# Transformer block: gated feed-forward, causal rotary attention, second gated feed-forward

A Trainium2 kernel in raw Bass, and a series of changes to it. Each change is traced through the code, then its result is given.

The kernel runs three blocks in turn: a gated feed-forward layer with the query, key and value projections, then attention, then a second gated feed-forward layer. Attention goes through 16 quads of four heads. For each quad a first pass of `NO` = 52 items (48 score pieces and 4 transposing "turns") finds the negated row maxima, which the sync queue copies into rows 96 and 97 of `qst`, so that the `keyed` matmuls subtract them before the exponential. In slot q the tensor engine mixes the `keyed` and `values` matmuls of quad q with first-pass items of quad q + 1, `SHARE[i]` of them per key block, while the last turn of quad q itself is issued at the start of its own slot. Counted semaphores order everything: `score_ready` and `max_ready` number the first-pass items, and `negmax_loaded`, `prob_ready`, `pv_ready`, `att_ready`, `att_stored` and `sums_loaded` tie the other engines and the DMA transfers together.

## The inputs

The reference program's inputs, by name, type and shape:

~~~text
L0_attn_x: float32 [4, 1024, 256]
L0_attn_Wq: float32 [256, 256]
L0_attn_bq: float32 [256]
L0_attn_Wk: float32 [256, 256]
L0_attn_bk: float32 [256]
L0_attn_Wv: float32 [256, 256]
L0_attn_bv: float32 [256]
L0_attn_Wo: float32 [256, 256]
L0_attn_bo: float32 [256]
L0_ffn_W1: float32 [1024, 256]
L0_ffn_W2: float32 [256, 1024]
L0_ffn_W3: float32 [1024, 256]
~~~

## The kernel

This version passes the check below. Parts that the changes do not touch are left out, as marked.

~~~python
from contextlib import ExitStack
import numpy as np
import concourse.bass as bass
from concourse import mybir
F32 = mybir.dt.float32
F32R = mybir.dt.float32r
I32 = mybir.dt.int32
ALU = mybir.AluOpType
ACT = mybir.ActivationFunctionType
AX = mybir.AxisListType
P = 128
B, S, D = 4, 1024, 256
HID = 1024
NH = 16
DH = D // NH
TOK = B * S
CH = 512
NC = TOK // CH
TPC = CH // P
KD = D // P
NHT = HID // P
EPS = 1e-5
QUADS = B * NH // 4
NB = S // P
NEG = -1e38
SCALE = float(DH) ** -0.5
def later(value):
    return not isinstance(value, int) or value > 0
def build_program(nc, x, w1t, w3t, w2t, wqkvo, bqk, bvo, cos_t, sin_t, hadamard, identity, causal, out):
    with ExitStack() as ctx:
        def sb(name, shape, dt=F32, scope=ctx):
            return scope.enter_context(nc.sbuf_tensor(name, shape, dt))
        def sem(name):
            return ctx.enter_context(nc.semaphore(name))
        dve_passed, pool_passed = sem("dve_passed"), sem("pool_passed")
        qk_d = nc.dram_tensor("qk_scratch", [2, 2, NC, D, CH], F32, kind="Internal").ap()
        v_d = nc.dram_tensor("v_scratch", [TOK, NH * 32], F32, kind="Internal").ap()
        x1_d = nc.dram_tensor("x1_scratch", [TOK, D], F32, kind="Internal").ap()
        att_d = nc.dram_tensor("att_scratch", [NC, D, CH], F32, kind="Internal").ap()
        rec_d = nc.dram_tensor("rec_scratch", [QUADS, 4, S], F32, kind="Internal").ap()
        head_d = nc.dram_tensor("head_scratch", [2, 2, S], F32, kind="Internal").ap()
# ... lines 42 to 54 left out
        ps = ctx.enter_context(nc.psum_tensor("ps", [P, 8, CH], F32))
        GATE, LIN, YB, TB = (0, 1), (2, 3), 4, 6
# ... lines 57 to 95 left out
        def ln_rstd(pool, f, n, seed_done, newton_done, rstd_done):
            pool.wait_ge(seed_done, 3 * n + 3)
            done = 11 * n
            for step in range(3):
                last = step == 2
                if step:
                    pool.wait_ge(newton_done, done)
# ... lines 103 to 108 left out
                pool.wait_ge(newton_done, done + 3)
                pool.tensor_tensor(f.rstd[:], f.rstd[:], f.newt[:], ALU.mult).then_inc(rstd_done if last else newton_done, 1)
                done = done + 4
        def ln_scale(dve, dst, src, f, n, rstd_done, done):
# ... lines 113 to 122 left out
        def pe_up(pe, f, n, hts, banks_free=None):
            for ht in hts:
                g, r = n * NHT + ht, ht % 2
                if ht == 0:
                    pe.wait_ge(xh_ready, KD * n + KD)
                    pe.wait_ge(xl_ready, KD * n + KD)
                    if banks_free is not None and later(banks_free[1]):
                        pe.wait_ge(*banks_free)
                for w_h, w_l, bank, freed, done in ((w1_h, w1_l, GATE[r], silu_ready, gate_ready),
# ... lines 132 to 140 left out
        def pe_down(pe, f, n, tiles):
            for j in tiles:
                dst = ps[:, YB + j // 2, (j % 2) * D:(j % 2 + 1) * D]
                if j % 2 == 0 and later(2 * n - 1 + j // 2):
                    pe.wait_ge(xo_ready, 2 * n - 1 + j // 2)
                for ht in range(NHT):
# ... lines 147 to 164 left out
        def act_hidden_high(act, f, n, ht):
            g, r = n * NHT + ht, ht % 2
            act.wait_ge(hid_ready, g + 1)
            if ht == 0 and later(TPC * n):
                act.wait_ge(y_ready, TPC * n)
            act.activation(f.hh[:, ht, :], f.hid[:, r, :], ACT.Identity).then_inc(hh_ready, 1)
# ... lines 171 to 209 left out
        def rows(dram, c):
            return dram[bass.ts(c, CH), :].rearrange("(j p) d -> p j d", p=P)
# ... lines 212 to 228 left out
        NPJ = 2 * KD
        PIECE_BANK = (GATE[0], LIN[0], GATE[1], LIN[1])
# ... lines 231 to 235 left out
            ffn_buffers(f1, scope, 1)
            cos_s, sin_s = sb("cos_s", [P, CH], F32, scope), sb("sin_s", [P, CH], F32, scope)
            with ExitStack() as weights:
                w1_raw = sb("w1_raw", [P, KD, HID], F32, weights)
                w3_raw = sb("w3_raw", [P, KD, HID], F32, weights)
                fa, fb = sb("fa", [P, NHT, D], F32, weights), sb("fb", [P, NHT, D], F32, weights)
                w2x_h, w2x_l = sb("w2x_h", [P, NHT, D], F32R, weights), sb("w2x_l", [P, NHT, D], F32R, weights)
                wp_raw = sb("wp_raw", [P, 4, KD, D], F32, weights)
                had_raw, had = sb("had_raw", [P, P], F32, weights), sb("had", [P, P], F32R, weights)
            vaug = sb("vaug", [P, TPC, NH, 32], F32, scope)
            x1n = sb("x1n", [P, TPC, D], F32, scope)
            x1h, x1l = sb("x1h", [P, KD, CH], F32R, scope), sb("x1l", [P, KD, CH], F32R, scope)
            qb = sb("qb", [P, 2, CH], F32, scope)
            swap = sb("swap", [P, 2, CH], F32, scope)
            qcos = sb("qcos", [P, 2, CH], F32, scope)
            rope = sb("rope", [P, 2, CH], F32, scope)
            rope_h, rope_l = sb("rope_h", [P, NPJ, CH], F32R, scope), sb("rope_l", [P, NPJ, CH], F32R, scope)
        q_loaded = [sem(f"q_loaded{a}") for a in range(3)]
        k_loaded = [sem(f"k_loaded{a}") for a in range(3)]
        vq_loaded = [sem(f"vq_loaded{a}") for a in range(3)]
        causal_loaded = sem("causal_loaded")
        clear_ready, ones_made, head_rows_stored = sem("clear_ready"), sem("ones_made"), sem("head_rows_stored")
        score_ready, max_ready, row_max_ready = sem("score_ready"), sem("max_ready"), sem("row_max_ready")
        negmax_loaded = [sem(f"negmax_loaded{r}") for r in range(2)]
        keyed_ready, prob_ready, masked_ready = sem("keyed_ready"), sem("prob_ready"), sem("masked_ready")
        pv_ready, att_ready, att_stored = sem("pv_ready"), sem("att_ready"), sem("att_stored")
        sums_loaded, rec_ready, rec_stored = sem("sums_loaded"), sem("rec_ready"), sem("rec_stored")
        KEYED, SCORE, ATT = 0, 3, 6
        STEPS = 4 * NB
        PIECES = []
        for i in range(NB):
            w = P * (i + 1)
            if w <= CH:
                PIECES.append((i, 0, w, max(w, 256), True))
            else:
                first = 384 if w == 640 else CH
                PIECES.append((i, 0, first, first, False))
                PIECES.append((i, first, w - first, max(w - first, 256), True))
        NP = len(PIECES)
        PER_HEAD = NP + 1
        ORDER = []
        for h in range(4):
            for k in range(NP):
                ORDER.append(("piece", h, k))
                if h and k == 2:
                    ORDER.append(("turn", h - 1, 0))
        ORDER.append(("turn", 3, 0))
        NO = len(ORDER)
        SHARE = (7, 8, 8, 7, 7, 5, 5, 4)
        STEP_PIECES = [(2 if S - (k // 4) * P > CH else 1) for k in range(STEPS)]
        PIECE_AT = [sum(STEP_PIECES[:k]) for k in range(STEPS + 1)]
        NK = PIECE_AT[STEPS]
        TURN_AT = [ORDER.index(("turn", h, 0)) for h in range(4)]
        qst, kst, vq = [None] * 3, [None] * 3, [None] * 3
        with ExitStack() as scope:
            def queries(a):
                qst[a] = [sb(f"qst{a}{g}", [P, S], F32R, scope) for g in range(2)]
            def keys(a):
                kst[a] = [sb(f"kst{a}{h}", [P, S], F32R, scope) for h in range(4)]
            def value_rows(a):
                vq[a] = sb(f"vq{a}", [P, NB, 4, 32], F32, scope)
            queries(1), keys(1), value_rows(1), value_rows(2)
            queries(0), keys(0), value_rows(0)
            queries(2), keys(2)
            prob = sb("prob", [P, 8, S], F32, scope)
        rec_loaded, att_loaded, bias_ready, norm_ready = sem("rec_loaded"), sem("att_loaded"), sem("bias_ready"), sem("norm_ready")
        ah_ready, al_ready, wo_ready, x2_ready = sem("ah_ready"), sem("al_ready"), sem("wo_ready"), sem("x2_ready")
        with ExitStack() as scope:
            input_buffers(f3, scope, 3)
            attn = sb("attn", [P, KD, CH], F32, scope)
            inv = sb("inv", [P, KD, CH], F32, scope)
# ... lines 307 to 322 left out
            def project_attention(pe, c, bank=TB):
                pe.wait_ge(ah_ready, KD * c + KD)
                pe.wait_ge(al_ready, KD * c + KD)
                for j in range(TPC):
                    dst, cols = ps[:, bank + j // 2, (j % 2) * D:(j % 2 + 1) * D], slice(j * P, (j + 1) * P)
                    for k in range(KD):
                        pe.matmul(dst, ah[:, k, cols], wp_h[:, 3, k, :], start=(k == 0), stop=False)
                        pe.matmul(dst, ah[:, k, cols], wp_l[:, 3, k, :], start=False, stop=False)
                        ins = pe.matmul(dst, al[:, k, cols], wp_h[:, 3, k, :], start=False, stop=(k == KD - 1))
                    ins.then_inc(wo_ready, 1)
# ... lines 333 to 335 left out
            def act_split(act, c):
                for k in range(KD):
                    act.wait_ge(norm_ready, KD * c + k + 1)
                    if k == 0 and later(TPC * c):
                        act.wait_ge(wo_ready, TPC * c)
                    act.activation(ah[:, k, :], attn[:, k, :], ACT.Identity).then_inc(ah_ready, 1)
# ... lines 342 to 366 left out
            def store_rec(sp, q):
                sp.wait_ge(rec_ready, q + 1)
                sp.dma_start(rec_d[q, :, :].rearrange("h (p n) -> (h p) n", n=32), rec[:])\
                  .then_inc(rec_stored, 16)
            def reciprocal(dve, q):
                dve.wait_ge(sums_loaded, 16 * 8 * (q + 1))
                if later(q):
                    dve.wait_ge(rec_stored, 16 * q)
                dve.reciprocal(rec[:], sums[:]).then_inc(rec_ready, 1)
            def clear_keys(pool, a, heads=range(4)):
                for h in heads:
                    if 4 * a + h:
                        pool.wait_ge(clear_ready, 4 * a + h)
                    pool.memset(kst[a][h][:].bitcast(F32), 0.0).then_inc(clear_ready, 1)
            def load_head_rows(sp, a):
                if a == 0:
                    sp.wait_ge(head_rows_stored, 16 * 4)
                sp.wait_ge(clear_ready, 4 * (a + 1))
                for h in range(4):
                    sp.dma_start(kst[a][h][96:98, :].bitcast(F32), head_d[h % 2]).then_inc(k_loaded[a], 16)
            def load_quad(sp, q, a):
                b, u = q // 4, q % 4
                if later(q - 2):
                    sp.wait_ge(pv_ready, NB * (q - 2))
                for part, row in ((0, 0), (1, 32), (0, 64)):
                    for g in range(2):
                        sp.dma_start(qst[a][g][row:row + 32, :].bitcast(F32).rearrange("r (u t) -> r u t", u=2),
                                     qk_d[part, 0, bass.ds(2 * b, 2), bass.ds(64 * u + 32 * g, 32), :]
                                     .rearrange("u r t -> r u t")).then_inc(q_loaded[a], 16)
                for part, row in ((0, 0), (0, 32), (1, 64)):
                    for h in range(4):
                        r = row + DH * (h % 2)
                        sp.dma_start(kst[a][h][r:r + DH, :].bitcast(F32).rearrange("r (u t) -> r u t", u=2),
                                     qk_d[part, 1, bass.ds(2 * b, 2), bass.ds(64 * u + DH * h, DH), :]
                                     .rearrange("u r t -> r u t")).then_inc(k_loaded[a], 16)
                sp.dma_start(vq[a][:].rearrange("p n h d -> p n (h d)"),
                             v_d[bass.ts(b, S), bass.ts(u, P)].rearrange("(n p) f -> p n f", p=P))\
                  .then_inc(vq_loaded[a], 16)
            def load_negmax(sp, q, a, heads):
                for h in heads:
                    sp.wait_ge(max_ready, NO * q + TURN_AT[h] + 1)
                    sp.dma_start(qst[a][h // 2][96 + h % 2:97 + h % 2, :].bitcast(F32),
                                 negmax[:, h % 2, :].bitcast(F32)).then_inc(negmax_loaded[h % 2], 16)
            def pe_first_pass(pe, q, a, j, n):
                kind, h, k = ORDER[n]
                s, bank = NO * q + n, SCORE + (NO * a + n) % 3
                if n == 0:
                    pe.wait_ge(q_loaded[a], 16 * 6 * (j + 1))
                    pe.wait_ge(k_loaded[a], 16 * (12 * (j + 1) + 4))
                if later(s - 2):
                    pe.wait_ge(max_ready, s - 2)
                if kind == "piece":
                    i, t0, _, cols, _ = PIECES[k]
                    pe.matmul(ps[:, bank, 0:cols], qst[a][h // 2][0:96, i * P:(i + 1) * P],
                              kst[a][h][0:96, t0:t0 + cols], start=True, stop=True).then_inc(score_ready, 1)
                else:
                    pe.wait_ge(row_max_ready, 4 * q + h + 1)
                    pe.transpose(ps[0:NB, bank, 0:P], part_max[:, h % 2, 0:NB], ident[:]).then_inc(score_ready, 1)
            def dve_first_pass(dve, q, a, n):
                kind, h, k = ORDER[n]
                ring = (NO * a + n) % 3
                s, bank, m = NO * q + n, SCORE + ring, part_max[:, h % 2, :]
                dve.wait_ge(score_ready, s + 1)
                if kind == "turn":
                    if later(2 * q + h // 2):
                        dve.wait_ge(negmax_loaded[h % 2], 16 * (2 * q + h // 2))
                    dve.tensor_scalar(negmax[:, h % 2, :], ps[0:NB, bank, 0:P], -1.0, None, ALU.mult)\
                       .then_inc(max_ready, 1)
                    return
                i, _, keys, _, diagonal = PIECES[k]
                to = m[:, i:i + 1] if i < 4 or not diagonal else m[:, 4 + i:5 + i]
                if diagonal:
                    dve.sem_inc(dve_passed)
                    dve.tensor_tensor_reduce(junk[:, ring, 0:keys], ps[:, bank, 0:keys], causal_s[:, CH - keys:CH],
                                             1.0, -3e38, ALU.add, ALU.max, to).then_inc(max_ready, 1)
                else:
                    dve.tensor_reduce(to, ps[:, bank, 0:keys], AX.X, ALU.max).then_inc(max_ready, 1)
                if k == NP - 1:
                    dve.wait_ge(max_ready, s + 1)
                    dve.tensor_tensor(m[:, 4:8], m[:, 4:8], m[:, 8:12], ALU.max).then_inc(row_max_ready, 1)
            with nc.Block() as block:
                @block.sync
                def _(sp):
# ... lines 450 to 489 left out
                    load_x(1)
                    store_x1(0)
                    def steady(c):
                        load_x(c + 1)
                        load_tables(c - 1)
                        store_projections(c - 1)
                        store_x1(c)
                    steady(1)
                    with sp.Fori(2, NC - 1) as c:
                        steady(c)
                    load_tables(NC - 2)
                    store_projections(NC - 2)
                    store_x1(NC - 1)
                    load_tables(NC - 1)
                    for j in range(NPJ):
                        sp.wait_ge(rope_h_stored[j], 16 * (NC - 1))
                        sp.wait_ge(rope_l_stored[j], 16 * (NC - 1))
                    sp.wait_ge(v_stored, 16 * (NC - 1))
                    for a in range(2):
                        load_head_rows(sp, a)
                        load_quad(sp, a, a)
                    store_projections(NC - 1)
                    load_negmax(sp, 0, 0, range(3))
                    for j in range(NPJ):
                        sp.wait_ge(rope_h_stored[j], 16 * NC)
                        sp.wait_ge(rope_l_stored[j], 16 * NC)
                    sp.wait_ge(v_stored, 16 * NC)
                    sp.wait_ge(xo_stored, 16 * NC)
                @block.tensor
                def _(pe):
                    def transpose_x(c):
                        pe.wait_ge(xn_ready, c + 1)
                        if later(TPC * (c - 1)):
                            pe.wait_ge(v_kept, TPC * (c - 1))
                        pe_transpose(pe, f1.xn, xT_ready)
                    def transpose_x1(c):
                        pe.wait_ge(x1n_ready, c + 1)
                        pe_transpose(pe, x1n, x1T_ready)
                    def project(c, silu_before, hid_before):
                        pe.wait_ge(x1h_ready, KD * c + KD)
                        pe.wait_ge(x1l_ready, KD * c + KD)
                        for j in range(NPJ):
                            which, e = j // KD, j % KD
                            bank, cols = PIECE_BANK[j], slice(e * P, (e + 1) * P)
                            if j % 2 == 0:
# ... lines 535 to 570 left out
                        pe_up(pe, f1, c, range(6), banks_free=(qb_ready, NPJ * (c - 1)))
                        transpose_x1(c - 1)
                        pe_up(pe, f1, c, (6, 7))
                        project(c - 1, NHT * c + NHT, NHT * c + NHT)
                    def down(c):
                        pe_down(pe, f1, c, (0, 1, 2))
                        transpose_x(c + 1)
                        pe_down(pe, f1, c, (3,))
                    pe.wait_ge(wp_h_ready, 1)
                    pe.wait_ge(wp_l_ready, 1)
                    steady(1)
                    down(1)
                    with pe.Fori(2, NC - 1) as c:
                        steady(c)
                        down(c)
                    steady(NC - 1)
                    pe_down(pe, f1, NC - 1, range(TPC))
                    pe.wait_ge(v_kept, TPC * (NC - 1))
                    transpose_x1(NC - 1)
                    pe.wait_ge(qb_ready, NPJ * (NC - 1))
                    project(NC - 1, NHT * NC, NHT * NC)
                    pe.wait_ge(qb_ready, NPJ * NC)
                    for n in range(NO - 1):
                        pe_first_pass(pe, 0, 0, 0, n)
                @block.scalar
                def _(act):
                    def biased(c, j):
                        m, r = NPJ * c + j, j % 2
                        act.wait_ge(proj_ready, m + 1)
                        if later(m - 1):
                            act.wait_ge(swap_ready, m - 1)
                            act.wait_ge(cos_ready, m - 1)
                        act.activation(qb[:, r, :], ps[:, PIECE_BANK[j], :], ACT.Identity,
                                       bias=bqk_s[:, j // KD, j % KD:j % KD + 1]).then_inc(qb_ready, 1)
                    def rope_high(c, j):
                        m, r = NPJ * c + j, j % 2
                        act.wait_ge(rope_ready, m + 1)
                        if later(16 * c):
                            act.wait_ge(rope_h_stored[j], 16 * c)
                        act.activation(rope_h[:, j, :], rope[:, r, :], ACT.Identity).then_inc(rope_h_ready, 1)
                    def projections(c):
                        biased(c, 0)
                        for j in range(1, NPJ):
                            biased(c, j)
                            rope_high(c, j - 1)
                        rope_high(c, NPJ - 1)
# ... lines 617 to 648 left out
                def _(dve):
# ... lines 650 to 681 left out
                    def projections(c):
# ... lines 683 to 687 left out
                        for j in range(TPC):
                            dve.wait_ge(v_ready, TPC * c + (j // 2) * 2 + 2)
                            if j == 0 and later(16 * c):
                                dve.wait_ge(v_stored, 16 * c)
                            dve.tensor_tensor(vaug[:, j, :, 0:DH],
# ... lines 693 to 738 left out
                    norm_mid(0)
                    def steady(c, last):
                        dve_hidden(dve, f1, c, range(2))
                        scale_mid(c - 1)
                        dve_hidden(dve, f1, c, (2,))
                        if not last:
                            norm_in(c + 1)
                        dve_hidden(dve, f1, c, (3,))
                        if not last:
                            scale_in(c + 1)
                        dve_hidden(dve, f1, c, (4, 5))
                        dve_x_low(dve, x1l, x1h, c - 1, x1h_ready, x1l_ready)
                        dve_hidden(dve, f1, c, (6, 7))
                        projections(c - 1)
                        if not last:
                            dve_x_low(dve, f1.xl, f1.xh, c + 1, xh_ready, xl_ready)
                        dve_residual(dve, f1, c, 16 * c)
                        if not last:
                            dve_keep_residual(dve, f1, c + 1)
                        norm_mid(c)
                    steady(1, False)
                    with dve.Fori(2, NC - 1) as c:
                        steady(c, False)
                    steady(NC - 1, True)
                    scale_mid(NC - 1)
                    dve_x_low(dve, x1l, x1h, NC - 1, x1h_ready, x1l_ready)
                    projections(NC - 1)
                    dve.wait_ge(causal_loaded, 16)
                    dve.wait_ge(head_rows_stored, 16 * 4)
                    for n in range(NO - 1):
                        dve_first_pass(dve, 0, 0, n)
                @block.gpsimd
                def _(pool):
                    def times_cos(c, j):
                        m, r = NPJ * c + j, j % 2
                        if j == 0:
                            pool.wait_ge(table_loaded, 32 * c + 32)
                        pool.wait_ge(qb_ready, m + 1)
                        if later(m - 1):
                            pool.wait_ge(rope_ready, m - 1)
                        pool.tensor_tensor(qcos[:, r, :], qb[:, r, :], cos_s[:], ALU.mult).then_inc(cos_ready, 1)
                    def rope_low(c, j):
                        m, r = NPJ * c + j, j % 2
                        pool.wait_ge(rope_h_ready, m + 1)
                        if later(16 * c):
                            pool.wait_ge(rope_l_stored[j], 16 * c)
                        pool.tensor_tensor(rope_l[:, j, :], rope[:, r, :], rope_h[:, j, :].bitcast(F32), ALU.subtract)\
                            .then_inc(rope_l_ready, 1)
                    def projections(c):
                        times_cos(c, 0)
                        for j in range(1, NPJ):
                            times_cos(c, j)
                            rope_low(c, j - 1)
                        rope_low(c, NPJ - 1)
                    ln_rstd(pool, f1, 0, seed_ready, newton_step, rstd_ready)
                    pool_hidden_low(pool, f1, 0, range(4))
                    ln_rstd(pool, f1, 1, seed_ready, newton_step, rstd_ready)
                    pool_hidden_low(pool, f1, 0, range(4, NHT))
                    pool.wait_ge(wp_h_ready, 1)
                    pool.tensor_tensor(wp_l[:], wp_raw[:], wp_h[:].bitcast(F32), ALU.subtract).then_inc(wp_l_ready, 1)
                    ln_rstd(pool, mid, 0, mid_seed, mid_newton, mid_rstd)
                    def steady(c, last):
                        pool_hidden_low(pool, f1, c, range(3))
                        if not last:
                            ln_rstd(pool, f1, c + 1, seed_ready, newton_step, rstd_ready)
                        pool_hidden_low(pool, f1, c, range(3, NHT))
                        projections(c - 1)
                        if last:
                            pool.wait_ge(xo_ready, 2 * NC)
                            clear_keys(pool, 0, (0, 1))
                            pool.wait_ge(clear_ready, 2)
                        ln_rstd(pool, mid, c, mid_seed, mid_newton, mid_rstd)
                    steady(1, False)
                    with pool.Fori(2, NC - 1) as c:
                        steady(c, False)
                    steady(NC - 1, True)
                    clear_keys(pool, 0, (2, 3))
                    clear_keys(pool, 1)
                    pool.wait_ge(clear_ready, 4 * 2)
                    projections(NC - 1)
            with nc.Block() as block:
                @block.sync
                def _(sp):
                    def store_att(q, half):
                        b, u = q // 4, q % 4
                        sp.wait_ge(att_ready, 2 * q + half + 1)
                        for h in range(4):
                            sp.dma_start(att_d[2 * b + half, bass.ds(64 * u + DH * h, DH), :],
                                         att[32 * h:32 * h + DH, half, :]).then_inc(att_stored, 16)
                            sp.dma_start(sums[32 * h + 16 * half:32 * h + 16 * half + 16, :],
                                         att[32 * h + DH:32 * h + DH + 1, half, :]).then_inc(sums_loaded, 16)
                    load_negmax(sp, 0, 0, (3,))
                    load_head_rows(sp, 2)
                    def slot(q, a, last=0):
                        if last < 1:
                            load_quad(sp, q + 2, (a + 2) % 3)
                        if last < 2:
                            load_negmax(sp, q + 1, (a + 1) % 3, range(3))
                        if last == 2:
                            sp.wait_ge(pv_ready, NB * q)
                            load_attention(sp, 0)
                            load_residual(sp, 0)
                        if later(q):
                            store_rec(sp, q - 1)
                        store_att(q, 0)
                        if last < 2:
                            load_negmax(sp, q + 1, (a + 1) % 3, (3,))
                        store_att(q, 1)
                    for q in range(3):
                        slot(q, q)
                    with sp.Fori(1, QUADS // 3 - 1) as j:
                        for a in range(3):
                            slot(3 * j + a, a)
                    slot(QUADS - 4, 0)
                    slot(QUADS - 3, 1)
                    slot(QUADS - 2, 2, last=1)
                    slot(QUADS - 1, 0, last=2)
                @block.tensor
                def _(pe):
                    def keyed(q, a, i, h, b):
                        if i == 0 and b == 0:
                            pe.wait_ge(negmax_loaded[h % 2], 16 * (2 * q + h // 2 + 1))
                        w = S - i * P
                        rows_used = 97 + h % 2
                        lhs = kst[a][h][0:rows_used, i * P:(i + 1) * P]
                        n = STEP_PIECES[4 * i + h]
                        at = PIECE_AT[4 * i + h] + b
                        if later(NK * q + at - 2):
                            pe.wait_ge(prob_ready, NK * q + at - 2)
                        cols = w // n
                        s0 = i * P + b * cols
                        if cols < 256:
                            s0, cols = S - 256, 256
                        pe.matmul(ps[:, KEYED + at % 3, 0:cols], lhs, qst[a][h // 2][0:rows_used, s0:s0 + cols],
                                  start=True, stop=True).then_inc(keyed_ready, 1)
                    def values(q, a, j, i, halves):
                        if i == 0 and 0 in halves:
                            pe.wait_ge(vq_loaded[a], 16 * (j + 1))
                        pe.wait_ge(prob_ready, NK * q + PIECE_AT[4 * i + 4])
                        pe.wait_ge(masked_ready, STEPS * q + 4 * i + 4)
                        for half in halves:
                            if half * CH + CH <= i * P:
                                continue
                            if i == 0 and later(2 * q - 1 + half):
                                pe.wait_ge(att_ready, 2 * q - 1 + half)
                            first = max(i * P, half * CH)
                            for h in range(4):
                                ins = pe.matmul(ps[32 * h:32 * h + 32, ATT + half, first - half * CH:CH],
                                                vq[a][:, i, h, :],
                                                prob[:, 4 * (i % 2) + h, first - i * P:half * CH + CH - i * P],
                                                start=(i == 0), stop=(i == 4 * half + 3), tile_position=(0, 32 * h))
                        if 1 in halves:
                            ins.then_inc(pv_ready, 1)
                    def slot(q, a, j, more=True):
                        n = 0
                        for k in range(STEPS):
                            i, h = k // 4, k % 4
                            if not more and k == 4 * 3:
                                pe.wait_ge(max_ready, NO * QUADS)
                                project_attention(pe, 0, SCORE)
                            for b in range(STEP_PIECES[k]):
                                keyed(q, a, i, h, b)
                                if k == 0 and b == 0:
                                    pe_first_pass(pe, q, a, j, NO - 1)
                                m, pieces = h * STEP_PIECES[k] + b, 4 * STEP_PIECES[k]
                                for _ in range(SHARE[i] * (m + 1) // pieces - SHARE[i] * m // pieces if more else 0):
                                    pe_first_pass(pe, q + 1, (a + 1) % 3, j + (a + 1) // 3, n)
                                    n += 1
                            if i and h == 1:
                                values(q, a, j, i - 1, (0,))
                            if i and h == 2:
                                values(q, a, j, i - 1, (1,))
                        values(q, a, j, NB - 1, (0, 1))
                    for q in range(3):
                        slot(q, q, 0)
                    with pe.Fori(1, QUADS // 3) as j:
                        for a in range(3):
                            slot(3 * j + a, a, j)
                    slot(QUADS - 1, 0, QUADS // 3, more=False)
                    transpose_x2(pe, 0, SCORE)
                @block.scalar
                def _(act):
                    def exponential(q, i, h):
                        if h == 0 and later(NB * q + i - 1):
                            act.wait_ge(pv_ready, NB * q + i - 1)
                        w = S - i * P
                        n = STEP_PIECES[4 * i + h]
                        skip = 256 - w if w < 256 else 0
                        cols = w // n
                        for b in range(n):
                            at = PIECE_AT[4 * i + h] + b
                            act.wait_ge(keyed_ready, NK * q + at + 1)
                            act.activation(prob[:, 4 * (i % 2) + h, b * cols:(b + 1) * cols],
                                           ps[:, KEYED + at % 3, skip:skip + cols], ACT.Exp, scale=SCALE)\
                               .then_inc(prob_ready, 1)
                    def evacuate(q, half):
                        act.wait_ge(pv_ready, NB * q + 4 * half + 4)
                        if later(q):
                            act.wait_ge(att_stored, 16 * 8 * q)
                            act.wait_ge(sums_loaded, 16 * 8 * q)
                        act.activation(att[:, half, :], ps[:, ATT + half, :], ACT.Identity).then_inc(att_ready, 1)
                    def slot(q, last=False):
                        for k in range(STEPS):
                            i, h = k // 4, k % 4
                            if last and k == 4 * 2:
                                act_split(act, 0)
                            if i == 5 and h == 0:
                                evacuate(q, 0)
                            exponential(q, i, h)
                        evacuate(q, 1)
                    slot(0)
                    slot(1)
                    with act.Fori(1, QUADS // 2 - 1) as j:
                        slot(2 * j)
                        slot(2 * j + 1)
                    slot(QUADS - 2)
                    slot(QUADS - 1, last=True)
                    act_x_high(act, f3.xh, NC, xT_ready, xh_ready, SCORE)
                @block.vector
                def _(dve):
                    def slot(q, a):
                        dve_first_pass(dve, q, a, NO - 1)
                        for n in range(NO // 2):
                            dve_first_pass(dve, q + 1, (a + 1) % 3, n)
                        if later(q):
                            reciprocal(dve, q - 1)
                        for n in range(NO // 2, NO - 1):
                            dve_first_pass(dve, q + 1, (a + 1) % 3, n)
                    for q in range(3):
                        slot(q, q)
                    with dve.Fori(1, QUADS // 3) as j:
                        for a in range(3):
                            slot(3 * j + a, a)
                    dve_first_pass(dve, QUADS - 1, 0, NO - 1)
                    reciprocal(dve, QUADS - 2)
                    normalise(dve, 0)
                    attention_out(dve, 0, SCORE)
                    scale_x2(dve, 0)
                    dve_x_low(dve, f3.xl, f3.xh, NC, xh_ready, xl_ready, SCORE)
                @block.gpsimd
                def _(pool):
                    clear_keys(pool, 2)
                    pool.wait_ge(clear_ready, 4 * 3)
                    def mask(q, i):
                        for h in range(4):
                            pool.wait_ge(prob_ready, NK * q + PIECE_AT[4 * i + h] + 1)
                            pool.sem_inc(pool_passed)
                            block_ = prob[:, 4 * (i % 2) + h, 0:P]
                            pool.affine_select(out=block_, in_=block_, compare_op=ALU.is_ge, fill=0.0, base=0,
                                               pattern=[[1, P]], channel_multiplier=-1).then_inc(masked_ready, 1)
                    with pool.Fori(0, QUADS - 1) as q:
                        for i in range(NB):
                            mask(q, i)
                    for i in range(NB):
                        mask(QUADS - 1, i)
                        if i == 1:
                            pool_split(pool, 0)
                        if i == 2:
                            add_bias(pool, 0)
                        if i == 5:
                            ln_rstd(pool, f3, NC, seed_ready, newton_step, rstd_ready)
            with nc.Block() as block:
                @block.sync
                def _(sp):
                    def store(c):
                        sp.wait_ge(xo_ready, 2 * (NC + c) + 2)
                        sp.dma_start(rows(out, c), f3.xo[:]).then_inc(xo_stored, 16)
                    load_attention(sp, 1)
                    load_residual(sp, 1)
                    store_rec(sp, QUADS - 1)
                    sp.wait_ge(att_stored, 16 * 8 * QUADS)
                    sp.wait_ge(rec_stored, 16 * QUADS)
                    load_attention(sp, 2)
                    store(0)
                    with sp.Fori(1, NC - 2) as c:
                        load_residual(sp, c + 1)
                        load_attention(sp, c + 2)
                        store(c)
                    load_residual(sp, NC - 1)
                    store(NC - 2)
                    store(NC - 1)
                    sp.wait_ge(xo_stored, 16 * 2 * NC)
                @block.tensor
                def _(pe):
                    with pe.Fori(0, NC - 1) as c:
                        pe_up(pe, f3, NC + c, range(4))
                        project_attention(pe, c + 1)
                        pe_up(pe, f3, NC + c, range(4, NHT))
                        pe_down(pe, f3, NC + c, (0, 1))
                        transpose_x2(pe, c + 1)
                        pe_down(pe, f3, NC + c, (2, 3))
                    pe_up(pe, f3, 2 * NC - 1, range(NHT))
                    pe_down(pe, f3, 2 * NC - 1, range(TPC))
                @block.scalar
                def _(act):
                    with act.Fori(0, NC - 1) as c:
                        act_up(act, f3, NC + c, (0, 1))
                        act_split(act, c + 1)
                        act_up(act, f3, NC + c, range(2, NHT))
                        act_x_high(act, f3.xh, NC + c + 1, xT_ready, xh_ready)
                    act_up(act, f3, 2 * NC - 1, range(NHT))
                @block.vector
                def _(dve):
                    dve_keep_residual(dve, f3, NC)
                    reciprocal(dve, QUADS - 1)
                    with dve.Fori(0, NC - 1) as c:
                        n = NC + c
                        dve_hidden(dve, f3, n, (0,))
                        normalise(dve, c + 1)
                        dve_hidden(dve, f3, n, range(1, 4))
                        attention_out(dve, c + 1)
                        dve_hidden(dve, f3, n, (4, 5))
                        scale_x2(dve, c + 1)
                        dve_hidden(dve, f3, n, (6, 7))
                        dve_x_low(dve, f3.xl, f3.xh, n + 1, xh_ready, xl_ready)
                        dve_residual(dve, f3, n, 16 * n)
                        dve_keep_residual(dve, f3, n + 1)
                    dve_hidden(dve, f3, 2 * NC - 1, range(NHT))
                    dve_residual(dve, f3, 2 * NC - 1, 16 * (2 * NC - 1))
                @block.gpsimd
                def _(pool):
                    with pool.Fori(0, NC - 1) as c:
                        pool_hidden_low(pool, f3, NC + c, (0,))
                        pool_split(pool, c + 1)
                        add_bias(pool, c + 1)
                        pool_hidden_low(pool, f3, NC + c, range(1, 4))
                        ln_rstd(pool, f3, NC + c + 1, seed_ready, newton_step, rstd_ready)
                        pool_hidden_low(pool, f3, NC + c, range(4, NHT))
                    pool_hidden_low(pool, f3, 2 * NC - 1, range(NHT))
def rotary_tables():
# ... lines 1069 to 1072 left out
    return np.tile(np.cos(angle), (P // DH, 1)), np.tile(np.sin(angle) * sign, (P // DH, 1))
# ... lines 1074 to 1078 left out
def kernel(**inputs):
# ... lines 1080 to 1096 left out
    args = [nc.dram_tensor(k, v.shape, mybir.dt.from_np(v.dtype), kind="ExternalInput").ap() for k, v in arrays.items()]
    out = nc.dram_tensor("out", (TOK, D), F32, kind="ExternalOutput").ap()
# ... lines 1099 to 1102 left out
~~~

## The check

Each version is built for the chip and then run in the instruction-level simulator with its race detector on. The run must end, and the outputs must be finite and agree with the reference within bounds. A version can fail by a data race (a PSUM bank conflict among them), a semaphore race, a deadlock, NaN or inf, wrong values, a read of memory that it has not written, or a refusal by the build. The simulator fills memory that was never written with NaN and refuses most reads of bytes that still belong to an earlier tile.

## Change 1, to the kernel above

~~~diff
--- before.py
+++ after.py
@@ -281,7 +281,7 @@
                     ORDER.append(("turn", h - 1, 0))
         ORDER.append(("turn", 3, 0))
         NO = len(ORDER)
-        SHARE = (7, 8, 8, 7, 7, 5, 5, 4)
+        SHARE = (8, 8, 7, 7, 7, 6, 6, 3)
         STEP_PIECES = [(2 if S - (k // 4) * P > CH else 1) for k in range(STEPS)]
         PIECE_AT = [sum(STEP_PIECES[:k]) for k in range(STEPS + 1)]
         NK = PIECE_AT[STEPS]
@@ -402,8 +402,8 @@
                 sp.dma_start(vq[a][:].rearrange("p n h d -> p n (h d)"),
                              v_d[bass.ts(b, S), bass.ts(u, P)].rearrange("(n p) f -> p n f", p=P))\
                   .then_inc(vq_loaded[a], 16)
-            def load_negmax(sp, q, a, heads):
-                for h in heads:
+            def load_negmax(sp, q, a):
+                for h in range(4):
                     sp.wait_ge(max_ready, NO * q + TURN_AT[h] + 1)
                     sp.dma_start(qst[a][h // 2][96 + h % 2:97 + h % 2, :].bitcast(F32),
                                  negmax[:, h % 2, :].bitcast(F32)).then_inc(negmax_loaded[h % 2], 16)
@@ -509,7 +509,7 @@
                         load_head_rows(sp, a)
                         load_quad(sp, a, a)
                     store_projections(NC - 1)
-                    load_negmax(sp, 0, 0, range(3))
+                    load_negmax(sp, 0, 0)
                     for j in range(NPJ):
                         sp.wait_ge(rope_h_stored[j], 16 * NC)
                         sp.wait_ge(rope_l_stored[j], 16 * NC)
@@ -590,7 +590,7 @@
                     pe.wait_ge(qb_ready, NPJ * (NC - 1))
                     project(NC - 1, NHT * NC, NHT * NC)
                     pe.wait_ge(qb_ready, NPJ * NC)
-                    for n in range(NO - 1):
+                    for n in range(NO):
                         pe_first_pass(pe, 0, 0, 0, n)
                 @block.scalar
                 def _(act):
@@ -765,7 +765,7 @@
                     projections(NC - 1)
                     dve.wait_ge(causal_loaded, 16)
                     dve.wait_ge(head_rows_stored, 16 * 4)
-                    for n in range(NO - 1):
+                    for n in range(NO):
                         dve_first_pass(dve, 0, 0, n)
                 @block.gpsimd
                 def _(pool):
@@ -827,13 +827,12 @@
                                          att[32 * h:32 * h + DH, half, :]).then_inc(att_stored, 16)
                             sp.dma_start(sums[32 * h + 16 * half:32 * h + 16 * half + 16, :],
                                          att[32 * h + DH:32 * h + DH + 1, half, :]).then_inc(sums_loaded, 16)
-                    load_negmax(sp, 0, 0, (3,))
                     load_head_rows(sp, 2)
                     def slot(q, a, last=0):
                         if last < 1:
                             load_quad(sp, q + 2, (a + 2) % 3)
                         if last < 2:
-                            load_negmax(sp, q + 1, (a + 1) % 3, range(3))
+                            load_negmax(sp, q + 1, (a + 1) % 3)
                         if last == 2:
                             sp.wait_ge(pv_ready, NB * q)
                             load_attention(sp, 0)
@@ -841,8 +840,6 @@
                         if later(q):
                             store_rec(sp, q - 1)
                         store_att(q, 0)
-                        if last < 2:
-                            load_negmax(sp, q + 1, (a + 1) % 3, (3,))
                         store_att(q, 1)
                     for q in range(3):
                         slot(q, q)
@@ -898,8 +895,6 @@
                                 project_attention(pe, 0, SCORE)
                             for b in range(STEP_PIECES[k]):
                                 keyed(q, a, i, h, b)
-                                if k == 0 and b == 0:
-                                    pe_first_pass(pe, q, a, j, NO - 1)
                                 m, pieces = h * STEP_PIECES[k] + b, 4 * STEP_PIECES[k]
                                 for _ in range(SHARE[i] * (m + 1) // pieces - SHARE[i] * m // pieces if more else 0):
                                     pe_first_pass(pe, q + 1, (a + 1) % 3, j + (a + 1) // 3, n)
@@ -957,19 +952,17 @@
                 @block.vector
                 def _(dve):
                     def slot(q, a):
-                        dve_first_pass(dve, q, a, NO - 1)
                         for n in range(NO // 2):
                             dve_first_pass(dve, q + 1, (a + 1) % 3, n)
                         if later(q):
                             reciprocal(dve, q - 1)
-                        for n in range(NO // 2, NO - 1):
+                        for n in range(NO // 2, NO):
                             dve_first_pass(dve, q + 1, (a + 1) % 3, n)
                     for q in range(3):
                         slot(q, q)
                     with dve.Fori(1, QUADS // 3) as j:
                         for a in range(3):
                             slot(3 * j + a, a)
-                    dve_first_pass(dve, QUADS - 1, 0, NO - 1)
                     reciprocal(dve, QUADS - 2)
                     normalise(dve, 0)
                     attention_out(dve, 0, SCORE)
~~~

The change issues the `NO - 1` turn with the rest of its quad's first pass, loads all four `negmax` heads in one `load_negmax` call and resizes `SHARE`. Two things are to be checked: whether the `SHARE` entries sum to the `NO` items that `dve_first_pass` consumes per slot, and whether `load_negmax(q + 1)` ahead of `store_att(q, 0)` leaves no cycle of waits between `max_ready`, `sums_loaded` and `att_stored`.

`SHARE` is now 8 + 8 + 7 + 7 + 7 + 6 + 6 + 3 = 52, and `NO` is 48 pieces plus 4 turns, also 52. Over one block the differences `SHARE[i] * (m + 1) // pieces - SHARE[i] * m // pieces` add up to `SHARE[i]`. The vector engine's loops take items 0 to 25 and 26 to 51. With 52 items before the slots and 15 slots of 52, `max_ready` reaches the 832 of `pe.wait_ge(max_ready, NO * QUADS)`.

In sync slot q, `load_negmax` waits up to `max_ready` 52(q + 1) + 52. On the way stands `reciprocal(dve, q - 1)`, which needs `sums_loaded` 128q and `rec_stored` 16(q - 1); sync slot q - 1 issued those transfers. `evacuate(q, 0)` needs `att_stored` and `sums_loaded` 128q, also from slot q - 1. The turns of heads 0 and 1 wait for the previous quad's loads, those of heads 2 and 3 for the loads of heads 0 and 1 that the same call issues first. No wait behind `max_ready` leads to `store_att(q, 0)`, so there is no circle.

Verdict: it passes the check.

Result: the version passed the check.

## Change 2, to the kernel above

~~~diff
--- before.py
+++ after.py
@@ -281,7 +281,7 @@
                     ORDER.append(("turn", h - 1, 0))
         ORDER.append(("turn", 3, 0))
         NO = len(ORDER)
-        SHARE = (7, 8, 8, 7, 7, 5, 5, 4)
+        SHARE = (8, 8, 7, 7, 7, 6, 5, 3)
         STEP_PIECES = [(2 if S - (k // 4) * P > CH else 1) for k in range(STEPS)]
         PIECE_AT = [sum(STEP_PIECES[:k]) for k in range(STEPS + 1)]
         NK = PIECE_AT[STEPS]
@@ -898,8 +898,6 @@
                                 project_attention(pe, 0, SCORE)
                             for b in range(STEP_PIECES[k]):
                                 keyed(q, a, i, h, b)
-                                if k == 0 and b == 0:
-                                    pe_first_pass(pe, q, a, j, NO - 1)
                                 m, pieces = h * STEP_PIECES[k] + b, 4 * STEP_PIECES[k]
                                 for _ in range(SHARE[i] * (m + 1) // pieces - SHARE[i] * m // pieces if more else 0):
                                     pe_first_pass(pe, q + 1, (a + 1) % 3, j + (a + 1) // 3, n)
@@ -957,7 +955,6 @@
                 @block.vector
                 def _(dve):
                     def slot(q, a):
-                        dve_first_pass(dve, q, a, NO - 1)
                         for n in range(NO // 2):
                             dve_first_pass(dve, q + 1, (a + 1) % 3, n)
                         if later(q):
~~~

The change removes the `NO - 1` call of `pe_first_pass` and of `dve_first_pass` from the attention slots and gives `SHARE` new entries. Two things are to be checked: whether every `max_ready` count that `load_negmax` awaits for head 3 is still reached, and whether `pe_first_pass` and `dve_first_pass` still handle the same items, so that each `score_ready` wait matches its own item.

The first block still runs `range(NO - 1)`, so `max_ready` stands at 51 when the slots begin. `load_negmax(sp, 0, 0, (3,))` waits for 52. The 52nd increment now comes from `dve_first_pass` for item 0 of quad 1, so the count is reached without the turn of head 3.

That turn carried `dve.wait_ge(negmax_loaded[h % 2], 16 * (2 * q + h // 2))`, here `negmax_loaded[1]` at 16, which held back head 3's load until head 1's had landed. Item 0 has no such wait: its `score_ready` 53 needs tensor items 0 and 1 of quad 1, and with `SHARE[0]` at 8 both are issued during `k == 0`, before `keyed` of head 1 waits for 16. So both loads can be in flight on `negmax_loaded[1]`. The Trainium skill's DMA page says that a later transfer's increments can then fill the count: the wait for 16 can pass before head 1's row is there.

At the second place both engines handle items 0 to 50, but number them by 52. The vector engine's wait after item 11 of quad 1 asks for 64 against 63 increments and never passes, eleven items after the race.

Verdict: it fails with a semaphore race.

Result: the version failed with a semaphore race.

~~~text
SemaphoreRace: SP (I-3477) increments semaphore 187:negmax_loaded1 from 16 to 32 and is not ordered after PE (I-4417)'s wait for it >= 16, which can be met by SP (I-309) (incremented it to 16) and also by this update: on hardware the wait may pass after either.
~~~

## Change 3, to the kernel above

~~~diff
--- before.py
+++ after.py
@@ -281,7 +281,7 @@
                     ORDER.append(("turn", h - 1, 0))
         ORDER.append(("turn", 3, 0))
         NO = len(ORDER)
-        SHARE = (7, 8, 8, 7, 7, 5, 5, 4)
+        SHARE = (8, 8, 7, 7, 7, 6, 5, 3)
         STEP_PIECES = [(2 if S - (k // 4) * P > CH else 1) for k in range(STEPS)]
         PIECE_AT = [sum(STEP_PIECES[:k]) for k in range(STEPS + 1)]
         NK = PIECE_AT[STEPS]
~~~

The change redistributes over the eight `i` blocks of a slot the next quad's `pe_first_pass` calls, by new entries in `SHARE`. Two things are to be checked: whether the `SHARE` entries sum to `NO - 1`, so that `n` covers every item `dve_first_pass` expects, and whether item `NO - 1` of quad `q` precedes item 0 of quad `q + 1` on the tensor engine when `SHARE[0]` is 8.

The new entries give 8 + 8 + 7 + 7 + 7 + 6 + 5 + 3 = 51. `NO` is 52, and in each block the calls add up to `SHARE[i]`, so `n` runs from 0 to 50. The vector engine takes `range(NO // 2)`, items 0 to 25, and `range(NO // 2, NO - 1)`, items 26 to 50. Both engines leave item 51 to the start of its own quad's slot.

With `SHARE[0]` at 8 and eight pieces, `m` = 0 gives 8 // 8 = 1 call, so item 0 of quad q + 1 falls into the same trip as the turn. In that trip the statements stand as `keyed`, then `pe_first_pass(pe, q, a, j, NO - 1)`, then the `for _` loop. The turn therefore makes `score_ready` increment 52q + 52 and item 0 makes 52q + 53, since matmuls complete in program order by the Trainium skill's PSUM page. `dve_first_pass` waits for `s + 1`, exactly these counts, in the same order. The two items use different `SCORE` banks, and of `max_ready` item 0 needs 52q + 50, which items before the turn have supplied.

Verdict: it passes the check.

Result: the version passed the check.

## Change 4, to the kernel above

~~~diff
--- before.py
+++ after.py
@@ -281,7 +281,7 @@
                     ORDER.append(("turn", h - 1, 0))
         ORDER.append(("turn", 3, 0))
         NO = len(ORDER)
-        SHARE = (7, 8, 8, 7, 7, 5, 5, 4)
+        SHARE = (8, 8, 7, 7, 7, 6, 4, 4)
         STEP_PIECES = [(2 if S - (k // 4) * P > CH else 1) for k in range(STEPS)]
         PIECE_AT = [sum(STEP_PIECES[:k]) for k in range(STEPS + 1)]
         NK = PIECE_AT[STEPS]
~~~

The change replaces the entries of `SHARE`, which set how many of the next quad's `pe_first_pass` calls follow the `keyed` pieces of each `i`. Two things are to be checked: whether the calls at `k == 0` keep `score_ready` in the order `dve_first_pass` consumes, and whether the eight entries sum to `NO - 1`, so that each item is issued exactly once per slot.

At `k == 0` and `b == 0`, `m` is 0, and 8 * 1 // 8 - 0 gives one call. The trip runs `keyed`, then the guarded `pe_first_pass(pe, q, a, j, NO - 1)`, and the `for _` loop last. Item 51 of quad q so takes number 52q + 51 and item 0 of quad q + 1 takes 52q + 52, with no item between them. The vector slot opens with `dve_first_pass(dve, q, a, NO - 1)` and then starts its loop at item 0. Its waits for `score_ready` 52q + 52 and 52q + 53 are thus each met by the matmul whose bank is read next.

The entries add to 8 + 8 + 7 + 7 + 7 + 6 + 4 + 4 = 51. Blocks 0 to 3 have eight pieces and blocks 4 to 7 have four; in blocks 6 and 7 every piece is followed by one call. `n` ends a slot having covered 0 to 50, each once, which is what the vector engine's `range(NO // 2)` and `range(NO // 2, NO - 1)` consume. Item 51 follows in the next slot, so each quad adds 52 to `max_ready`.

Verdict: it passes the check.

Result: the version passed the check.

## Change 5, to the kernel above

~~~diff
--- before.py
+++ after.py
@@ -281,7 +281,7 @@
                     ORDER.append(("turn", h - 1, 0))
         ORDER.append(("turn", 3, 0))
         NO = len(ORDER)
-        SHARE = (7, 8, 8, 7, 7, 5, 5, 4)
+        SHARE = (7, 8, 7, 7, 7, 6, 5, 4)
         STEP_PIECES = [(2 if S - (k // 4) * P > CH else 1) for k in range(STEPS)]
         PIECE_AT = [sum(STEP_PIECES[:k]) for k in range(STEPS + 1)]
         NK = PIECE_AT[STEPS]
~~~

The change moves one of the next quad's `pe_first_pass` calls per slot from `i` equal to 2 to `i` equal to 5, by editing `SHARE`. Two things are to be checked: whether the `SHARE` entries sum to the `NO - 1` items that the slot must issue, and whether the `max_ready` wait in `pe_first_pass` protects each `SCORE` bank from reuse under the new spacing.

The entries are 7 + 8 + 7 + 7 + 7 + 6 + 5 + 4 = 51. Each block's calls add up to its entry, so `n` passes through 0 to 50 and item 51 stays with the guarded call at `k == 0`. With `SHARE[0]` at 7, `m` = 0 gives 7 // 8 = 0 calls, so the first item of quad q + 1 comes after the second `keyed` piece, behind that turn. The vector engine takes the turn first and then items 0 to 50.

Item `s` is written to bank `SCORE + (NO * a + n) % 3`. Since q is 3j + a and 3 * 52 is a multiple of 3, this is `SCORE` plus `s` modulo 3, and the last user of the bank is item `s` - 3. `pe.wait_ge(max_ready, s - 2)` passes after the increments of items 0 to `s` - 3, each attached to the vector instruction that reads the bank. The wait counts items and takes no account of how many `keyed` matmuls lie between them. `keyed` itself writes banks 0 to 2 and `values` banks 6 and 7, so no other write enters the three `SCORE` banks before `project_attention` in the last slot, which first waits for `max_ready` `NO * QUADS`.

Verdict: it passes the check.

Result: the version passed the check.

## Change 6, on top of change 5

~~~diff
--- before.py
+++ after.py
@@ -827,9 +827,9 @@
                                          att[32 * h:32 * h + DH, half, :]).then_inc(att_stored, 16)
                             sp.dma_start(sums[32 * h + 16 * half:32 * h + 16 * half + 16, :],
                                          att[32 * h + DH:32 * h + DH + 1, half, :]).then_inc(sums_loaded, 16)
-                    load_negmax(sp, 0, 0, (3,))
                     load_head_rows(sp, 2)
                     def slot(q, a, last=0):
+                        load_negmax(sp, q, a, (3,))
                         if last < 1:
                             load_quad(sp, q + 2, (a + 2) % 3)
                         if last < 2:
@@ -841,8 +841,6 @@
                         if later(q):
                             store_rec(sp, q - 1)
                         store_att(q, 0)
-                        if last < 2:
-                            load_negmax(sp, q + 1, (a + 1) % 3, (3,))
                         store_att(q, 1)
                     for q in range(3):
                         slot(q, q)
@@ -898,7 +896,7 @@
                                 project_attention(pe, 0, SCORE)
                             for b in range(STEP_PIECES[k]):
                                 keyed(q, a, i, h, b)
-                                if k == 0 and b == 0:
+                                if k == 0 and b == STEP_PIECES[0] - 1:
                                     pe_first_pass(pe, q, a, j, NO - 1)
                                 m, pieces = h * STEP_PIECES[k] + b, 4 * STEP_PIECES[k]
                                 for _ in range(SHARE[i] * (m + 1) // pieces - SHARE[i] * m // pieces if more else 0):
~~~

The change moves the head 3 `load_negmax` to the start of its own quad's sync slot and issues item `NO - 1` after the last `keyed` piece of step 0. Two things are to be checked: whether item `NO - 1` still precedes item 0 of quad `q + 1` in `pe_first_pass`, and whether the sync queue's waits on `max_ready` and `att_ready` in their new order can all be met.

`STEP_PIECES[0]` is 2, so the turn is now issued at `b` = 1. `SHARE[0]` is 7: at `m` = 0 the loop makes 7 // 8 = 0 calls, and at `m` = 1 it makes 14 // 8 - 0 = 1, after the guarded statement. Item 51 of quad q thus still goes before item 0 of quad q + 1, and its `score_ready` number 52q + 52 is the one that the vector slot awaits first. The turn does not depend on `more`, so quad 15 has it too.

Sync slot q now begins with a wait for `max_ready` 52q + 52. The turn behind it needs heads 0 and 1 of quad q, loaded in slot q - 1, and the reciprocal ahead of it in vector slot q - 1 needs sums stored in sync slot q - 2. Slot q - 1 ends on `att_ready` 2q, which `evacuate(q - 1, 1)` gives after the values of quad q - 1; these need the head 3 load of quad q - 1, which slot q - 1 issues at its start, and not that of quad q. `reciprocal(dve, q - 1)` finds its sums stored by slot q - 1. Each of these waits reaches back to an earlier slot or an earlier statement, so all are met.

Verdict: it passes the check.

Result: the version passed the check.

## Change 7, on top of change 6

~~~diff
--- before.py
+++ after.py
@@ -281,7 +281,7 @@
                     ORDER.append(("turn", h - 1, 0))
         ORDER.append(("turn", 3, 0))
         NO = len(ORDER)
-        SHARE = (7, 8, 7, 7, 7, 6, 5, 4)
+        SHARE = (8, 8, 7, 7, 7, 6, 4, 4)
         STEP_PIECES = [(2 if S - (k // 4) * P > CH else 1) for k in range(STEPS)]
         PIECE_AT = [sum(STEP_PIECES[:k]) for k in range(STEPS + 1)]
         NK = PIECE_AT[STEPS]
~~~

The change replaces the entries of `SHARE`, which set how many of the next quad's `pe_first_pass` calls follow each `keyed` piece. Two things are to be checked: whether the `SHARE` entries sum to `NO - 1`, and whether at `k == 0` item `NO - 1` of quad `q` is issued before item 0 of quad `q + 1`, as the `score_ready` waits of `dve_first_pass` assume.

The entries are 8 + 8 + 7 + 7 + 7 + 6 + 4 + 4 = 51, so the number of calls per slot is right: `n` covers items 0 to 50 and the turn is issued separately.

In the version it starts from, the turn is guarded by `b == STEP_PIECES[0] - 1`, which is `b` = 1. With `SHARE[0]` at 8, `m` = 0 already gives 8 // 8 = 1 call. In slot 0 the tensor engine therefore issues `keyed` piece 0, item 0 of quad 1, `keyed` piece 1, and only then item 51 of quad 0. The first block left `score_ready` at 51, so item 0 makes the 52nd increment and the turn the 53rd.

The vector slot opens with `dve_first_pass(dve, q, a, NO - 1)`, which waits for `score_ready` 52. Item 0, written to bank 4, satisfies it. The `negmax` instruction then reads partitions 0 to 7 of bank 3, as 51 is a multiple of 3, while the transpose into that bank may still be running or not begun. By the Trainium skill's PSUM page two engines in one bank and quadrant collide, and nothing orders this write before the read.

Verdict: it fails with a data race.

Result: the version failed with a data race.

~~~text
PsumBankConflict: PSUM bank conflict (core 0): DVE READ(ps) and the earlier PE WRITE(ps) both use PSUM bank 3, partitions 0-31, and nothing orders them: the earlier instruction is PE instruction #2119 and engine DVE is only synchronized with PE instructions through #2117. Two engines may not access one 2048-byte PSUM bank within the same 32-partition quadrant at the same time, reads included and whether or not their bytes overlap (here partitions 0-7 on PE and 0-7 on DVE): the bank is one single-ported RAM per partition and the hardware does not arbitrate. On trn2 the NEFF runs to completion and NRT reports TRAINIUM_NC_ERROR_TYPE_PSUM_COLLISION (NRT_EXEC_COMPLETED_WITH_ERR, code 1004), a colliding read can return corrupted data and a colliding Activation or DVE write is mostly dropped; measured for every pairing of a PE write, an Activation read or write and a DVE read or write in one block, clean across quadrants and across banks. Order the two with a semaphore wait, or put them on different banks. (neuron-cc's scheduler fences such pairs, in a pass concourse does not run; Tile serializes the accesses to each PSUM bank.)
[cut]
~~~
